# A change to a kernel

A Trainium2 kernel in raw Bass. Each change is traced through the code before it is run; then its result is given, and at the end why.

## The inputs

From the reference program:

~~~python
kernel_name = 'mk_perceiver_d1_seqx_r8_638a38'
~~~

The reference program's inputs, by name, type and shape:

~~~text
x: float32 [128, 32, 256]
ctx_1024: float32 [128, 257, 128]
L0_xattn_Wq: float32 [256, 2048]
L0_xattn_Wk: float32 [128, 2048]
L0_xattn_Wv: float32 [128, 2048]
L0_xattn_Wo: float32 [2048, 256]
L0_xattn_gq: float32 [128]
L0_xattn_gk: float32 [128]
L0_attn_mu_x: float32 [256]
L0_attn_Wx1: float32 [256, 160]
L0_attn_Wx2: float32 [5, 32, 256]
L0_attn_Wr: float32 [256, 128]
L0_attn_Ww1: float32 [256, 64]
L0_attn_Ww2: float32 [64, 128]
L0_attn_bw: float32 [128]
L0_attn_Wk: float32 [256, 128]
L0_attn_Wv: float32 [256, 256]
L0_attn_Wg: float32 [256, 256]
L0_attn_bonus: float32 [32, 4]
L0_attn_gn_w: float32 [8]
L0_attn_gn_b: float32 [8]
L0_attn_Wo: float32 [256, 256]
L0_ffn_w_gate: float32 [1024, 256]
L0_ffn_w_up: float32 [1024, 256]
L0_ffn_w_down: float32 [256, 1024]
~~~

## The kernel

This version passes the check below. Parts that the changes do not touch are left out, as marked.

~~~python
from contextlib import ExitStack
import concourse.bass as bass
from concourse import mybir
F32=mybir.dt.float32; F32R=mybir.dt.float32r; BF16=mybir.dt.bfloat16; I32=mybir.dt.int32
ACT=mybir.ActivationFunctionType; ALU=mybir.AluOpType; AX=mybir.AxisListType
P=128
def new_semaphore(nc, held, name):
    held.append(nc.alloc_semaphore(name))
    return held[-1]
def ge(eng, sem, val):
    if isinstance(val, int) and val <= 0: return
    eng.wait_ge(sem, val)
# ... lines 13 to 24 left out
def key_norms(nc, held, ctx_dram, wk_dram, rk_dram, wq_dram, wv_dram, wo_dram, wq, wk, wv, wo, wq_hi, wq_lo):
    B, SKV, C = ctx_dram.shape
    N = wk_dram.shape[1]
    H = N // P
    GROUPS = B // 4
    HALF = 4 * P
    CH = N // 2
    with ExitStack() as st:
        sb = lambda n, s, d: st.enter_context(nc.sbuf_tensor(n, s, d))
# ... lines 34 to 44 left out
        rk = [sb(f"kn_rk{i}", [P, 8 * H], F32) for i in range(2)]
# ... lines 46 to 66 left out
        def _(sp):
# ... lines 68 to 85 left out
            with sp.Fori(0, GROUPS // 2 - 1) as i:
# ... lines 87 to 89 left out
            sp.wait_ge(ct_turned, 2 * (GROUPS - 2) + 2)
            sp.dma_start(rows[0][0:B, 0, :], ctx_dram[:, 2 * P, :]).then_inc(rows_loaded[0], 16)
            for s in range(2):
                store_rk(GROUPS // 2 - 1, s)
            sp.wait_ge(step_ready, 4 * GROUPS + 4)
            sp.dma_start(rk_dram[:, :, 2 * P:2 * P + 1], rk[0][0:B, 0:H].rearrange("p (h o) -> p h o", o=1),
# ... lines 96 to 98 left out
            for s in range(2):
                sp.wait_ge(rkt_stored[s], 16 * 2 * (GROUPS // 2))
        @block.tensor
        def _(pe):
# ... lines 103 to 124 left out
            def turn_rk(g, s):
                pe.wait_ge(step_ready, 4 * g + 4)
                ge(pe, rkt_copied, g)
                pe.transpose(rk_turned[:, :], rk[s][:, :], ident[:, :]).then_inc(rkt_ready, 1)
# ... lines 129 to 142 left out
            with pe.Fori(1, GROUPS // 2 - 1) as i:
                body(i)
            i = GROUPS // 2 - 1
# ... lines 146 to 155 left out
        def _(act):
# ... lines 157 to 162 left out
            def squares(m, k, c):
                n = 8 * m + 2 * k + c
                act.wait_ge(keys_ready, n + 1)
                ge(act, ssq_ready, n - 1)
                act.activation(sq[c][:, :], keys[c][:, :], ACT.Square).then_inc(sq_ready, 1)
            def roots(g, s, sums, width=8 * H):
                act.wait_ge(ssq_ready, sums)
# ... lines 170 to 175 left out
            def body(i, first=False):
                for j in range(4):
                    split_hi(4 * i + j + 1, j + 1)
                    for k in range(4):
                        for c in range(2):
                            squares(4 * i + j, k, c)
# ... lines 182 to 192 left out
            with act.Fori(1, GROUPS // 2) as i:
                body(i)
            for c in range(2):
                squares(2 * GROUPS, 0, c)
            roots(GROUPS - 1, 1, 16 * GROUPS)
            roots(GROUPS, 0, 16 * GROUPS + 2, H)
            copy_rkt(GROUPS - 2, 0, 32 * (GROUPS // 2 - 1))
            copy_rkt(GROUPS - 1, 1, 32 * (GROUPS // 2 - 1))
        @block.vector
        def _(dve):
# ... lines 203 to 210 left out
            def sums(m, j, k, c):
                n = 8 * m + 2 * k + c
                if k == 0 and c == 0 and j % 2 == 0:
                    ge(dve, ms_ready, (m // 2 - 1) if isinstance(m, int) else sums_g[0])
                    ge(dve, root_ready, (m // 2 - 1) if isinstance(m, int) else sums_g[0])
                s = (j // 2) % 2
                t = 4 * (k % 2) + 2 * (j % 2) + k // 2
                dve.wait_ge(sq_ready, n + 1)
                dve.tensor_reduce(ssq[s][:, t * H + c * (H // 2):t * H + (c + 1) * (H // 2)],
                                  sq[c][:, :].rearrange("p (h d) -> p h d", d=P), AX.X, ALU.add).then_inc(ssq_ready, 1)
# ... lines 221 to 225 left out
            def body(i, first=False):
                for j in range(4):
# ... lines 228 to 230 left out
                    for k in range(4):
                        for c in range(2):
                            sums(4 * i + j, j, k, c)
# ... lines 234 to 239 left out
            with dve.Fori(1, GROUPS // 2) as i:
                body(i)
            for c in range(2):
                sums(2 * GROUPS, 0, 0, c)
            rough_inverse(GROUPS - 1)
            rough_inverse(GROUPS, H)
        @block.gpsimd
        def _(pool):
# ... lines 248 to 250 left out
            def inverse_root(g, s, sums, width=8 * H):
                wait_apart(pool, mark[:, 2 * s:2 * s + 1], const, (ssq_ready, sums), (step_ready, 4 * g))
                pool.tensor_scalar(ms[:, 0:width], ssq[s][:, 0:width], 1.0 / P, 1e-5, ALU.mult, ALU.add).then_inc(ms_ready, 1)
# ... lines 254 to 259 left out
                pool.tensor_scalar(step[:, 0:width], step[:, 0:width], -0.5, 1.5, ALU.mult, ALU.add).then_inc(step_ready, 1)
                pool.wait_ge(step_ready, 4 * g + 3)
                ge(pool, rkt_ready, g - 1)
                pool.tensor_tensor(rk[s][:, 0:width], step[:, 0:width], rough[:, 0:width], ALU.mult).then_inc(step_ready, 1)
# ... lines 264 to 274 left out
            with pool.Fori(1, GROUPS // 2) as i:
                for s in range(2):
                    inverse_root(2 * i + s, s, 32 * i + 16 * s + 16)
            inverse_root(GROUPS, 0, 16 * GROUPS + 2, H)
PER = 8
def query_norms(nc, held, x_dram, wq_hi, wq_lo, xT_dram, rq_dram):
    B, SQ, DIM = x_dram.shape
    N = wq_hi.shape[2]
    H = N // P
# ... lines 284 to 286 left out
    with ExitStack() as st:
        def sb(n, s, d=F32): return st.enter_context(nc.sbuf_tensor("qn_" + n, s, d))
# ... lines 289 to 311 left out
        def _(sp):
            def load(t):
                ge(sp, xln_ready, t - 3)
                sp.dma_start(x[t % 4][:, :], x_tok[t * P:(t + 1) * P, :]).then_inc(x_loaded[t % 4], 16)
            for t in range(3):
                load(t)
            for t in range(TILES):
                if t + 3 < TILES:
                    load(t + 3)
# ... lines 321 to 329 left out
        def _(pe):
            def columns(t):
                pe.wait_ge(xln_ready, t + 1)
                ge(pe, xlo_ready, t - 1)
                for a in range(2):
                    mm = pe.transpose(b_col[t % 2][:, a * P:(a + 1) * P], xln[t % 2][:, a * P:(a + 1) * P], ident[:, :])
                mm.then_inc(x_turned, 1)
# ... lines 337 to 347 left out
            columns(0)
            for t in range(TILES):
                pe.wait_ge(xhi_ready, t + 1)
                pe.wait_ge(xlo_ready, t + 1)
                for c in range(PARTS):
                    queries(t, c)
                    if c == 0 and t + 1 < TILES:
                        columns(t + 1)
        @block.scalar
        def _(act):
            def normalise(t):
                n = t % 2
                act.wait_ge(norm_ready, 3 * (t + 1))
                ge(act, x_turned, t - 1)
                act.activation(xln[n][:, :], x[t % 4][:, :], ACT.Identity, bias=shift[t % 4][:, 0:1], scale=rstd[t % 4][:, 0:1]).then_inc(xln_ready, 1)
# ... lines 363 to 373 left out
            normalise(0)
            x_hi(0)
            normalise(1)
            for t in range(TILES):
                for c in range(PARTS):
# ... lines 379 to 381 left out
                    if c == 1 and t + 2 < TILES:
                        normalise(t + 2)
        @block.vector
        def _(dve):
            def statistics(t):
                n = t % 2
                dve.wait_ge(x_loaded[t % 4], 16 * (t // 4 + 1))
                dve.bn_stats(stats[n][:, :], x[t % 4][:, :]).then_inc(stats_ready, 1)
                dve.wait_ge(stats_ready, t + 1)
                ge(dve, norm_ready, 3 * (t - 3))
                dve.bn_aggr(mv[t % 4][:, :], stats[n][:, :]).then_inc(mv_ready, 1)
# ... lines 393 to 399 left out
            def sums(t, c):
                m = PARTS * t + c
                if c == 0:
                    ge(dve, rq_ready, 2 * (t - 2) + 1)
                dve.wait_ge(qsq_ready, m + 1)
                dve.tensor_reduce(qss[t % 2][:, 4 * c:4 * c + 4], qsq[m % 4][:, :].rearrange("p (h d) -> p h d", d=P), AX.X, ALU.add)\
                    .then_inc(qss_ready, 1)
            dve.memset(mhalf[:, :], -0.5).then_inc(const_ready, 1)
            for t in range(3):
                statistics(t)
            x_lo(0)
            for t in range(TILES):
                for c in range(PARTS):
                    sums(t, c)
                    if c == 0 and t + 1 < TILES:
                        x_lo(t + 1)
                    if c == 1 and t + 3 < TILES:
                        statistics(t + 3)
        @block.gpsimd
        def _(pool):
            make_identity(pool, ident, ident_ready)
            pool.wait_ge(const_ready, 1)
            def inverse_std(t):
                n = t % 4
                pool.wait_ge(mv_ready, t + 1)
                ge(pool, xln_ready, t - 3)
                pool.tensor_scalar(varx[n][:, :], mv[n][:, 1:2], 1e-5, None, ALU.add).then_inc(norm_ready, 1)
                pool.wait_ge(norm_ready, 3 * t + 1)
                pool.tensor_tensor(rstd[n][:, :], varx[n][:, :], mhalf[:, 0:1], ALU.pow).then_inc(norm_ready, 1)
                pool.wait_ge(norm_ready, 3 * t + 2)
                pool.tensor_scalar(shift[n][:, :], mv[n][:, 0:1], rstd[n][:, 0:1], -1.0, ALU.mult, ALU.mult).then_inc(norm_ready, 1)
            def inverse_root(t):
                pool.wait_ge(qss_ready, PARTS * (t + 1))
                ge(pool, rq_ready, 2 * t)
                pool.tensor_scalar(ms[:, :], qss[t % 2][:, :], 1.0 / P, 1e-5, ALU.mult, ALU.add).then_inc(rq_ready, 1)
                pool.wait_ge(rq_ready, 2 * t + 1)
                pool.tensor_tensor(rq[:, t, :], ms[:, :], mhalf[:, :], ALU.pow).then_inc(rq_ready, 1)
            for t in range(3):
                inverse_std(t)
            for t in range(TILES):
                if t + 3 < TILES:
                    inverse_std(t + 3)
# ... lines 442 to 447 left out
def cross_attention(nc, held, x_dram, ctx_dram, wq, wk, wv, wo, qk_hi, qk_lo, vo_hi, vo_lo, gq_dram, gk_dram, rk_dram, xT_dram, rq_dram, vs_dram, ps_dram, x1_dram, weights, ident):
    B, SQ, DIM = x_dram.shape
    SKV, C = ctx_dram.shape[1:]
    N = wk.shape[1]
    H = N // P
# ... lines 453 to 459 left out
    with ExitStack() as st:
        def sb(n, s, d, stack=st): return stack.enter_context(nc.sbuf_tensor("ca_" + n, s, d))
# ... lines 462 to 565 left out
        rk = [sb(f"rk{n}", [P, 4, SKV], F32) for n in range(2)]
# ... lines 567 to 601 left out
        def live(b, n=B):
            return not isinstance(b, int) or 0 <= b < n
# ... lines 604 to 637 left out
        def _(sp):
# ... lines 639 to 643 left out
            def load_rk(b, n):
                ge(sp, sc_used, 4 * b - 4)
                for hh in range(4):
                    src = rk_dram[bass.ds(b, 1), hh:H:4, 0:SKV]
                    sp.dma_start(rk[n][hh * SQ:(hh + 1) * SQ, :, :], src.broadcast_to((SQ, 4, SKV))).then_inc(rk_loaded[n], 16)
# ... lines 649 to 873 left out
        def _(dve):
# ... lines 875 to 884 left out
            def scaled(b, bb, r, g):
# ... lines 886 to 892 left out
                dve.tensor_tensor_reduce(sc[bb % 4][:, g, :], b_sc[g % 2][:, 0:SKV], rk[n][:, g, :],
# ... lines 894 to 903 left out
            def slot(b, bb, r):
# ... lines 905 to 907 left out
                if (bb - 10) % 4 == 0:
                    Q, n = quad(bb - 10, r), (bb - 10) // 4 % 2
                    if live(Q, QUADS):
# ... lines 911 to 913 left out
                        dve.tensor_tensor(x1[n][:, :], b_out[:, 0:DIM], xres[n][:, :], ALU.add).then_inc(x1_ready, 1)
# ... lines 915 to 998 left out
def time_mixing(nc, held, x1_dram, mu_dram, wx1_dram, wx2_dram, wr_dram, ww1_dram, ww2_dram, bw_dram, wk_dram, wv_dram,
                wg_dram, bonus_dram, gw_dram, gb_dram, wo_dram, x2_dram):
    B, SQ, DIM = x1_dram.shape
    NMIX, RLO = wx2_dram.shape[0:2]
    NH, HQK = bonus_dram.shape
    DK, DV, GLO = wr_dram.shape[1], wv_dram.shape[1], ww1_dram.shape[1]
    HV = gw_dram.shape[0]
    ST = HQK * HV
    T = 4
    GROUPS = SQ // T
    TOK = T * B
    ORDER = [1, 0, 2, 3, 4]
    with ExitStack() as st:
        def sb(n, s, d=F32): return st.enter_context(nc.sbuf_tensor("tm_" + n, s, d))
# ... lines 1013 to 1017 left out
        wr, wk, wv, wg = sb("wr", [P, 2, DK]), sb("wk", [P, 2, DK]), sb("wv", [P, 2, DV]), sb("wg", [P, 2, DV])
        ww1, ww2 = sb("ww1", [P, 2, GLO]), sb("ww2", [GLO + 1, DK])
        wo = sb("wo", [P, 2, DIM])
        mu, bonus = sb("mu", [P, 2]), sb("bonus", [P, DK])
        gw, gb, eps = sb("gw", [P, 1]), sb("gb", [P, 1]), sb("eps", [P, 1])
        mhalf, vmean = sb("mhalf", [P, T]), sb("vmean", [P, 2 * NH])
        xg = [sb(f"xg{n}", [P, T, DIM]) for n in range(2)]
        xr = [sb(f"xr{n}", [P, T, DIM]) for n in range(2)]
        junk, xn = sb("junk", [P, T, DIM]), sb("xn", [P, T, DIM])
        total, nmean, ssq, rstd, shiftn = (sb(w, [P, T]) for w in ("total", "nmean", "ssq", "rstd", "shiftn"))
        varx = sb("varx", [P, T])
        xT = [sb(f"xT{n}", [P, 2, B + TOK]) for n in range(2)]
        dT, xp = sb("dT", [P, 2, TOK]), sb("xp", [P, 2, TOK])
        z, zl = sb("z", [P, TOK]), sb("zl", [RLO, TOK])
        mix = [sb(f"mix{n}", [P, TOK]) for n in range(5)]
        xm = [sb(f"xm{n}", [P, 2, TOK]) for n in range(NMIX)]
        hT = sb("hT", [GLO + 1, TOK])
        rk = [sb(f"rk{n}", [P, T, 2 * DK]) for n in range(2)]
# ... lines 1036 to 1043 stand in the diff
        var, std, ors = sb("var", [P, T * NH]), sb("std", [P, T * NH]), sb("ors", [P, T * NH])
        oT = sb("oT", [P, 2, TOK])
        x2 = [sb(f"x2{n}", [P, T, DIM]) for n in range(2)]
        b_t = [pb(f"b_t{n}") for n in range(2)]
        b_a = [pb(f"b_a{n}") for n in range(2)]
        b_o = [pb(f"b_o{n}") for n in range(2)]
        S = pb("S", ST * NH)
        w_loaded, wv_ready = sem("w_loaded"), sem("wv_ready")
        ident_ready, const_ready = sem("ident_ready"), sem("const_ready")
        xg_loaded, xr_loaded, x2_stored = ([sem(f"{w}{n}") for n in range(2)] for w in ("xg_loaded", "xr_loaded", "x2_stored"))
        sum_ready, nmean_ready, ssq_ready, norm_ready, xn_ready = (sem(n) for n in ("sum_ready", "nmean_ready", "ssq_ready", "norm_ready", "xn_ready"))
        turned, xT_ready, tail_ready, dT_ready, xp_ready = (sem(n) for n in ("turned", "xT_ready", "tail_ready", "dT_ready", "xp_ready"))
        z_filled, z_ready, mix_filled, mix_ready, xm_ready = (sem(n) for n in ("z_filled", "z_ready", "mix_filled", "mix_ready", "xm_ready"))
        h_filled, h_ready = sem("h_filled"), sem("h_ready")
        rk_filled, rk_taken, v_filled, v_taken, g_filled, sg_ready = \
            (sem(n) for n in ("rk_filled", "rk_taken", "v_filled", "v_taken", "g_filled", "sg_ready"))
        dec_ready, kv_ready, rku_ready, own_ready, ownv_ready, scan = \
            (sem(n) for n in ("dec_ready", "kv_ready", "rku_ready", "own_ready", "ownv_ready", "scan"))
# ... lines 1062 to 1064 left out
        NM, SC = 10, 4 * T
        WEIGHTS = 14 + 2 * (P // HV)
        def live(j):
            return 0 <= j < GROUPS
        def run(step):
            for j in range(GROUPS + 2):
                step(j, j % 2)
        @block.sync
        def _(sp):
            def load(j):
                ge(sp, xn_ready, j - 1)
                sp.dma_start(xg[j % 2][:, :, :], x1_dram[:, T * j:T * (j + 1), :]).then_inc(xg_loaded[j % 2], 16)
            load(0)
            load(1)
# ... lines 1079 to 1083 left out
            sp.dma_start(ww2[GLO:GLO + 1, :], bw_dram.rearrange("(a n) -> a n", a=1)).then_inc(w_loaded, 16)
            for a in range(2):
                sp.dma_start(mu[:, a:a + 1], mu_dram[a * P:(a + 1) * P].rearrange("(p a) -> p a", a=1)).then_inc(w_loaded, 16)
            sp.dma_start(bonus[:, :], bonus_dram.rearrange("(a h) k -> a (h k)", a=1).broadcast_to((P, DK))).then_inc(w_loaded, 16)
            for h in range(P // HV):
                for w, d in ((gw, gw_dram), (gb, gb_dram)):
                    sp.dma_start(w[h * HV:(h + 1) * HV, :], d.rearrange("(v a) -> v a", a=1)).then_inc(w_loaded, 16)
            def store(j):
                n = j % 2
                sp.dma_start(xr[n][:, :, :], x1_dram[:, T * j:T * (j + 1), :]).then_inc(xr_loaded[n], 16)
# ... lines 1094 to 1102 stand in the diff
        @block.tensor
        def _(pe):
            pe.wait_ge(ident_ready, 2)
            def columns(j):
                pe.wait_ge(xn_ready, j + 1)
                ge(pe, mix_ready, NM * j)
                for a in range(2):
                    for t in range(T):
                        mm = pe.transpose(b_t[a][:, t * P:(t + 1) * P], xn[:, t, a * P:(a + 1) * P], ident[:, :])
# ... lines 1112 to 1118 stand in the diff
                    mm.then_inc(z_filled, 1)
            def mixing(j, k):
                c, a = ORDER[k // 2], k % 2
                if k == 0:
                    pe.wait_ge(z_ready, 2 * (j + 1))
                    pe.wait_ge(xp_ready, 2 * (j + 1))
                ge(pe, mix_ready, NM * j + k - 1)
                w, zz = (wx2[RLO * c:RLO * (c + 1), a * P:(a + 1) * P], z[RLO * c:RLO * (c + 1), :]) if c < 4 \
                    else (wx2l[:, a * P:(a + 1) * P], zl[:, :])
# ... lines 1128 to 1133 stand in the diff
            def project(j, t):
                if t == 0:
                    pe.wait_ge(h_ready, j + 1)
                    pe.wait_ge(xm_ready, NM * j + 8)
                s = slice(t * P, (t + 1) * P)
                ge(pe, rk_taken, T * j + t)
                for k, (c, w) in enumerate(((0, wr), (2, wk))):
                    for a in range(2):
# ... lines 1142 to 1154 stand in the diff
            def turn_normed(j, n):
                pe.wait_ge(on_ready, j + 1)
                ge(pe, x2_ready, 2 * j)
                for a in range(2):
                    for t in range(T):
                        mm = pe.transpose(b_o[a][:, t * P:(t + 1) * P], o[n][:, t, a * P:(a + 1) * P], ident[:, :])
                    mm.then_inc(o_turned, 1)
            def output(j):
                pe.wait_ge(oT_ready, 2 * (j + 1))
                for t in range(T):
# ... lines 1165 to 1169 left out
            def step(j, n):
                if live(j):
                    for k in range(4):
                        mixing(j, k)
                    decay(j)
                    for k in range(4, 6):
                        mixing(j, k)
                if live(j - 2):
                    turn_normed(j - 2, n)
                if live(j):
# ... lines 1180 to 1195 stand in the diff
            low_rank(0)
# ... lines 1197 to 1209 stand in the diff
                    s = act.activation(junk[:, t, :], xg[n][:, t, :], ACT.Square, bias=nmean[:, t:t + 1], accum_out=ssq[:, t:t + 1])
                s.then_inc(ssq_ready, 1)
            def normalise(j):
                n = j % 2
                act.wait_ge(norm_ready, 3 * (j + 1))
                ge(act, turned, 2 * j)
                for t in range(T):
                    s = act.activation(xn[:, t, :], xg[n][:, t, :], ACT.Identity, bias=shiftn[:, t:t + 1], scale=rstd[:, t:t + 1])
                s.then_inc(xn_ready, 1)
            def columns(j):
                n = j % 2
                ge(act, xm_ready, NM * (j - 1))
                ge(act, dT_ready, 2 * (j - 1))
                for a in range(2):
                    act.wait_ge(turned, 2 * j + a + 1)
                    act.activation(xT[n][:, a, B:B + TOK], b_t[a][:, :], ACT.Copy).then_inc(xT_ready, 1)
                if live(j + 1):
                    act.wait_ge(xT_ready, 2 * (j + 1))
                    ge(act, dT_ready, 2 * j)
                    act.activation(xT[1 - n][:, :, 0:B], xT[n][:, :, TOK:TOK + B], ACT.Copy).then_inc(tail_ready, 1)
            def low_rank(j):
                ge(act, mix_filled, NM * j)
                for k, out in enumerate((z[:, :], zl[:, :])):
                    act.wait_ge(z_filled, 2 * j + k + 1)
                    act.activation(out, b_a[k][0:out.shape[0], :], ACT.Tanh).then_inc(z_ready, 1)
# ... lines 1235 to 1238 left out
            def take(j, n, t):
                if t == 0:
                    ge(act, scan, SC * (j - 1))
                    ge(act, ownv_ready, T * (j - 1))
                    ge(act, kv_ready, T * (j - 1))
                    ge(act, rku_ready, 2 * T * (j - 1))
                act.wait_ge(rk_filled, T * j + t + 1)
                act.activation(rk[n][:, t, :], b_a[0][:, 0:2 * DK], ACT.Copy)
                act.activation(dec[n][:, t, :], b_a[0][:, 2 * DK:3 * DK], ACT.Exp).then_inc(rk_taken, 1)
                act.wait_ge(v_filled, T * j + t + 1)
                act.activation(v[n][:, t, :], b_a[1][:, 0:DV], ACT.Copy).then_inc(v_taken, 1)
            def gates(j, n):
                ge(act, oT_ready, 2 * (j - 1))
                for f in range(2):
                    act.wait_ge(g_filled, 2 * j + f + 1)
                    act.activation(sgT[n][:, f, :], b_a[f][:, :], ACT.Silu).then_inc(sg_ready, 1)
            def step(j, n):
                if live(j - 2):
# ... lines 1257 to 1264 stand in the diff
                        act.activation(b_o[a][:, :], b_o[a][:, :], ACT.Identity, bias=gb[:, 0:1], scale=gw[:, 0:1]).then_inc(affine, 1)
                if live(j):
# ... lines 1267 to 1289 stand in the diff
            low_rank(0)
            run(step)
        @block.vector
        def _(dve):
            def shift(j):
                n = j % 2
                for a in range(2):
                    dve.wait_ge(xT_ready, 2 * j + a + 1)
                    ge(dve, tail_ready, j)
                    ge(dve, mix_ready, NM * j)
                    dve.tensor_tensor(dT[:, a, :], xT[n][:, a, 0:TOK], b_t[a][:, :], ALU.subtract).then_inc(dT_ready, 1)
                for a in range(2):
                    dve.wait_ge(dT_ready, 2 * j + a + 1)
                    ge(dve, z_filled, 2 * j)
                    dve.scalar_tensor_tensor(out=xp[:, a, :], in0=dT[:, a, :], scalar=mu[:, a:a + 1], in1=b_t[a][:, :],
                                             op0=ALU.mult, op1=ALU.add).then_inc(xp_ready, 1)
            def mixing(j, k):
                dve.wait_ge(mix_filled, NM * j + k + 1)
                ge(dve, xm_ready, NM * j + k - 4)
                dve.tensor_tensor(mix[k % 5][:, :], b_t[k % 2][:, :], dT[:, k % 2, :], ALU.mult).then_inc(mix_ready, 1)
            state = S[:, :].rearrange("p (h v k) -> p h v k", h=NH, k=HQK)
            def per_key(w):
                return w.rearrange("p (h k) -> p h k", k=HQK).unsqueeze(2).broadcast_to((P, NH, HV, HQK))
            def scan_out(j, n, t):
                c = SC * j + 4 * t
# ... lines 1315 to 1321 stand in the diff
                dve.wait_ge(scan, c + 1)
# ... lines 1323 to 1332 stand in the diff
                dve.tensor_reduce(own[:, t, :], rku[:, t, :].rearrange("p (h k) -> p h k", k=HQK), AX.X, ALU.add).then_inc(own_ready, 1)
            def variance(j):
                dve.wait_ge(osq_ready, j + 1)
                ge(dve, std_ready, j)
                dve.tensor_reduce(var[:, :], osq[:, :].rearrange("p (h v) -> p h v", v=HV), AX.X, ALU.add).then_inc(var_ready, 1)
            def inverse_root(j):
                dve.wait_ge(std_ready, j + 1)
                ge(dve, on_ready, j)
                dve.reciprocal(ors[:, :], std[:, :]).then_inc(ors_ready, 1)
            def gate(j, n):
                ge(dve, o_filled, 2 * j)
                for a in range(2):
                    dve.wait_ge(affine, 2 * j + a + 1)
                    dve.wait_ge(sg_ready, 2 * j + a + 1)
                    dve.tensor_tensor(oT[:, a, :], b_o[a][:, :], sgT[n][:, a, :], ALU.mult).then_inc(oT_ready, 1)
            def residual(j, n):
                dve.wait_ge(xr_loaded[n], 16 * (j // 2 + 1))
                ge(dve, x2_stored[n], 16 * (j // 2))
                for h in range(2):
                    dve.wait_ge(o_filled, 2 * j + h + 1)
                    dve.tensor_tensor(x2[n][:, 2 * h:2 * h + 2, :].rearrange("p t d -> p (t d)"), b_o[h][:, :],
                                      xr[n][:, 2 * h:2 * h + 2, :].rearrange("p t d -> p (t d)"), ALU.add).then_inc(x2_ready, 1)
            def step(j, n):
                now, before, back = live(j), live(j - 1), live(j - 2)
                def mixes(*ks):
# ... lines 1358 to 1399 stand in the diff
            dve.memset(S[:, :], 0.0).then_inc(const_ready, 1)
            dve.memset(xT[0][:, :, 0:B], 0.0).then_inc(const_ready, 1)
            dve.wait_ge(w_loaded, 16 * WEIGHTS)
            dve.tensor_reduce(vmean[:, :], wv[:, :, :].rearrange("p a (h v) -> p (a h) v", v=HV), AX.X, ALU.add).then_inc(wv_ready, 1)
            dve.wait_ge(wv_ready, 1)
            dve.scalar_tensor_tensor(out=wv[:, :, :].rearrange("p a (h v) -> p (a h) v", v=HV),
                                     in0=vmean[:, :].unsqueeze(2).broadcast_to((P, 2 * NH, HV)), scalar=-1.0 / HV,
                                     in1=wv[:, :, :].rearrange("p a (h v) -> p (a h) v", v=HV), op0=ALU.mult, op1=ALU.add).then_inc(wv_ready, 1)
            dve.wait_ge(const_ready, 5)
            shift(0)
            run(step)
        @block.gpsimd
# ... lines 1412 to 1422 stand in the diff
                ge(pool, xn_ready, j)
                pool.tensor_tensor(rstd[:, :], varx[:, :], mhalf[:, :], ALU.pow).then_inc(norm_ready, 1)
                pool.wait_ge(norm_ready, 3 * j + 2)
                pool.tensor_tensor(shiftn[:, :], nmean[:, :], rstd[:, :], ALU.mult).then_inc(norm_ready, 1)
            def mixing(j, n, k):
                q, a = k // 2, k % 2
                if k == 0:
                    ge(pool, g_filled, 2 * j)
                pool.wait_ge(mix_ready, NM * j + k + 1)
# ... lines 1432 to 1441 stand in the diff
                pool.tensor_tensor(rku[:, t, :], rk[n][:, t, 0:DK], rk[n][:, t, DK:2 * DK], ALU.mult).then_inc(rku_ready, 1)
                pool.wait_ge(rku_ready, 2 * (T * j + t) + 1)
# ... lines 1444 to 1451 stand in the diff
                w = o[n][:, :, :].rearrange("p t (h v) -> p (t h) v", v=HV)
                pool.tensor_tensor(w, w, ors[:, :].unsqueeze(2).broadcast_to((P, T * NH, HV)), ALU.mult).then_inc(on_ready, 1)
            def step(j, n):
                now, before, back = live(j), live(j - 1), live(j - 2)
                def mixes(*ks):
# ... lines 1457 to 1488 stand in the diff
def feed_forward(nc, held, x2_dram, wg_dram, wu_dram, wd_dram, had_dram, out_dram):
    B, SQ, DIM = x2_dram.shape
    F = wg_dram.shape[0]
    FC = F // P
    HF = F // 2
    TILES = SQ
    with ExitStack() as st:
        def sb(n, s, d=F32, stack=st): return stack.enter_context(nc.sbuf_tensor("ff_" + n, s, d))
        def pb(n, w=512, stack=st): return stack.enter_context(nc.psum_tensor("ff_" + n, [P, w], F32))
        def sem(n): return new_semaphore(nc, held, "ff_" + n)
# ... lines 1499 to 1505 left out
        with ExitStack() as sw:
# ... lines 1507 to 1529 left out
            def _(dve):
# ... lines 1531 to 1533 left out
                for n in range(3):
                    dve.wait_ge(loaded[n], 16)
                    dve.tensor_reduce(part[:, n:n + 1], w[n][:, :], AX.X, ALU.add, apply_absolute_value=True).then_inc(part_ready, 1)
# ... lines 1537 to 1549 left out
                for n in range(3):
                    dve.tensor_scalar(w[n][:, :], w[n][:, :], inv[:, n:n + 1], 1.0, ALU.mult, ALU.min).then_inc(ternary, 1)
                    dve.wait_ge(ternary, 3 * n + 1)
                    dve.tensor_scalar(w[n][:, :], w[n][:, :], -1.0, MAGIC, ALU.max, ALU.add).then_inc(ternary, 1)
                    dve.wait_ge(ternary, 3 * n + 2)
                    dve.tensor_scalar(wt[n][:, :], w[n][:, :], -MAGIC, None, ALU.add).then_inc(ternary, 1)
# ... lines 1556 to 1603 left out
        g_filled, u_filled, sg_ready, hid_ready, paired = (sem(n) for n in ("g_filled", "u_filled", "sg_ready", "hid_ready", "paired"))
# ... lines 1605 to 1612 left out
        def live(t):
            return not isinstance(t, int) or 0 <= t < TILES
# ... lines 1615 to 1625 left out
        def _(sp):
            def load(t, n):
                ge(sp, x_turned, t - 3)
                ge(sp, stats_ready, t - 3)
                sp.dma_start(x[n % 4][:, :], tile_of(x2_dram, t)).then_inc(x_loaded[n % 4], 16)
            def step(t, n):
                if live(t + 3):
                    load(t + 3, n + 3)
# ... lines 1634 to 1639 left out
            for t in range(3):
                load(t, t)
# ... lines 1642 to 1645 left out
        def _(pe):
# ... lines 1647 to 1652 left out
            def gate_up(t, n, h):
                pe.wait_ge(qT_ready, t + 1)
                ge(pe, sg_ready, 2 * t + h)
# ... lines 1656 to 1729 left out
        def _(act):
            def gate(t, n, h):
# ... lines 1732 to 1734 left out
                act.activation(sg[h][:, :], b_g[:, :], ACT.Silu, scale=cg[n % 4][:, 0:1]).then_inc(sg_ready, 1)
# ... lines 1736 to 1771 left out
        def _(dve):
            def statistics(t, n):
                dve.wait_ge(x_loaded[n % 4], 16 * ((t - n % 4) // 4 + 1) if isinstance(t, int) else 4 * (t - n % 4) + 16)
                dve.bn_stats(stats[n % 4][:, :], x[n % 4][:, :]).then_inc(stats_ready, 1)
                wait_apart(dve, cell(n % 4), None, (stats_ready, t + 1), (rstd_ready, 2 * (t - 3)))
                dve.bn_aggr(mv[n % 4][:, :], stats[n % 4][:, :]).then_inc(mv_ready, 1)
            def hidden(t, n, h):
                dve.wait_ge(sg_ready, 2 * t + h + 1)
                dve.wait_ge(u_filled, 2 * t + h + 1)
                dve.tensor_tensor(hid0[:, :] if h == 0 else b_u[:, :], sg[h][:, :], b_u[:, :], ALU.mult).then_inc(hid_ready, 1)
            def pair(t, n):
                dve.wait_ge(hid_ready, 2 * t + 2)
                ge(dve, flies, 4 * (t - 1) - 2)
                dve.tensor_tensor(fly[n % 2][:, 0:HF], hid0[:, :], b_u[:, :], ALU.add).then_inc(paired, 1)
                dve.tensor_tensor(fly[n % 2][:, HF:F], hid0[:, :], b_u[:, :], ALU.subtract).then_inc(paired, 1)
            def step(t, n):
                if live(t - 1):
                    hidden(t - 1, n - 1, 0)
                if live(t):
                    c, m = QN * t, n % 4
                    dve.wait_ge(y_filled, t + 1)
                    dve.tensor_reduce(amax[m][:, :], rot, AX.X, ALU.max, apply_absolute_value=True).then_inc(quant, 1)
# ... lines 1794 to 1805 left out
                if live(t + 2) and live(t):
                    statistics(t + 2, n + 2)
                if live(t - 3):
                    c, m, k = SM * (t - 3), (n - 3) % 2, (n - 3) % 4
                    dve.wait_ge(h_filled, t - 2)
                    dve.tensor_reduce(amax2[m][:, :], b_h[:, :], AX.X, ALU.max, apply_absolute_value=True).then_inc(small, 1)
# ... lines 1812 to 1818 left out
                if live(t - 4):
# ... lines 1820 to 1824 left out
                    dve.scalar_tensor_tensor(out=out[m][:, :], in0=delta, scalar=cd[m][:, 0:1], in1=xr[m][:, :],
                                             op0=ALU.mult, op1=ALU.add).then_inc(out_ready, 1)
            statistics(0, 0)
            statistics(1, 1)
            run(dve, step)
        @block.gpsimd
        def _(pool):
            const = mhalf[0:1, 0:1]
            def butterflies(t, n):
# ... lines 1834 to 1836 left out
                for q, (dst, apart) in enumerate(((mid[m], FC // 4), (flown[m], FC // 8))):
# ... lines 1838 to 1840 left out
                    for k, op in enumerate((ALU.add, ALU.subtract)):
# ... lines 1842 to 1844 left out
            def inverse_std(t, n):
                wait_apart(pool, cell(4 + n % 4), const, (mv_ready, t + 1), (quant, QN * (t - 4) + 4))
                pool.tensor_scalar(rstd[n % 4][:, 0:1], mv[n % 4][:, 1:2], EPS, None, ALU.add).then_inc(rstd_ready, 1)
                pool.wait_ge(rstd_ready, 2 * t + 1)
                pool.tensor_tensor(rstd[n % 4][:, 1:2], rstd[n % 4][:, 0:1], mhalf[:, :], ALU.pow).then_inc(rstd_ready, 1)
            def step(t, n):
# ... lines 1851 to 1853 left out
                if live(t + 2) and live(t):
                    inverse_std(t + 2, n + 2)
            inverse_std(0, 0)
            inverse_std(1, 1)
            run(pool, step)
def perceiver_layer(nc, x, ctx, wq, wk, wv, wo, gq, gk, mu, wx1, wx2, wr, ww1, ww2, bw, twk, twv, twg, bonus, gn_w, gn_b, two,
                    w_gate, w_up, w_down, hadamard, out):
    B, SQ, DIM = x.shape
    heads = wk.shape[1] // P
    rk = nc.dram_tensor("key_norms", [B, heads, (ctx.shape[1] + 3) // 4 * 4], F32).ap()
# ... lines 1864 to 1871 left out
    with ExitStack() as st:
# ... lines 1873 to 1879 left out
        with ExitStack() as sq:
            wq_hi, wq_lo = (sq.enter_context(nc.sbuf_tensor(n, [P, 2, N], F32R)) for n in ("wq_hi", "wq_lo"))
            key_norms(nc, held, ctx, wk, rk, wq, wv, wo, wq_raw, wk_raw, wv_raw, wo_raw, wq_hi, wq_lo)
            query_norms(nc, held, x, wq_hi, wq_lo, xT, rq)
        cross_attention(nc, held, x, ctx, wq_raw, wk_raw, wv_raw, wo_raw, qk_hi, qk_lo, vo_hi, vo_lo, gq, gk, rk, xT, rq, vs, ps, x1, weights, ident)
# ... lines 1885 to 1913 left out
~~~

## The check

Each version is built for the chip and then run in the instruction-level simulator with its race detector on. The run must end, and the outputs must be finite and agree with the reference within bounds. A version can fail by a data race, a semaphore race, a deadlock, NaN or inf, wrong values, a read of memory that it has not written, or a refusal by the build. The simulator fills memory that was never written with NaN and refuses most reads of bytes that still belong to an earlier tile.

## Change 1, to the kernel above

~~~diff
--- before.py
+++ after.py
@@ -1036,8 +1036,8 @@
         dec = [sb(f"dec{n}", [P, T, DK]) for n in range(2)]
         v = [sb(f"v{n}", [P, T, DV]) for n in range(2)]
         sgT = [sb(f"sgT{n}", [P, 2, TOK]) for n in range(2)]
-        prod = [sb(f"prod{n}", [P, NH, HV, HQK + 1]) for n in range(2)]
-        kv = [sb(f"kv{n}", [P, NH, HV, HQK]) for n in range(2)]
+        prod = [sb(f"prod{n}", [P, NH, HV, HQK + 1]) for n in range(T)]
+        kv = [sb(f"kv{n}", [P, NH, HV, HQK]) for n in range(T)]
         rku, own = sb("rku", [P, T, DK]), sb("own", [P, T, NH])
         o = [sb(f"o{n}", [P, T, DV]) for n in range(2)]
         osq = sb("osq", [P, T * DV])
@@ -1094,9 +1094,10 @@
                 sp.wait_ge(x2_ready, 2 * (j + 1))
                 sp.dma_start(x2_dram[:, T * j:T * (j + 1), :], x2[n][:, :, :]).then_inc(x2_stored[n], 16)
             load(2)
+            load(3)
             for j in range(GROUPS):
-                if j + 3 < GROUPS:
-                    load(j + 3)
+                if j + 4 < GROUPS:
+                    load(j + 4)
                 store(j)
             for n in range(2):
                 sp.wait_ge(x2_stored[n], 16 * (GROUPS // 2))
@@ -1112,7 +1113,8 @@
                     mm.then_inc(turned, 1)
             def low_rank(j):
                 pe.wait_ge(xp_ready, 2 * (j + 1))
-                ge(pe, sg_ready, 2 * j)
+                ge(pe, rk_taken, T * j)
+                ge(pe, v_taken, T * j)
                 for k, (m0, m1) in enumerate(((0, P), (P, NMIX * RLO))):
                     for a in range(2):
                         mm = pe.matmul(b_a[k][0:m1 - m0, :], wx1[:, a, m0:m1], xp[:, a, :], start=(a == 0), stop=(a == 1))
@@ -1128,6 +1130,7 @@
                 pe.matmul(b_t[a][:, :], w, zz, start=True, stop=True).then_inc(mix_filled, 1)
             def decay(j):
                 pe.wait_ge(xm_ready, NM * j + 2)
+                ge(pe, sg_ready, 2 * j - 1)
                 for a in range(2):
                     mm = pe.matmul(b_a[0][0:GLO, :], ww1[:, a, :], xm[1][:, a, :], start=(a == 0), stop=(a == 1))
                 mm.then_inc(h_filled, 1)
@@ -1142,13 +1145,18 @@
                         pe.matmul(b_a[0][:, k * DK:(k + 1) * DK], xm[c][:, a, s], w[:, a, :], start=(a == 0), stop=(a == 1))
                 pe.matmul(b_a[0][:, 2 * DK:3 * DK], hT[:, s], ww2[:, :], start=True, stop=True).then_inc(rk_filled, 1)
                 ge(pe, v_taken, T * j + t)
+                if t == 0:
+                    ge(pe, sg_ready, 2 * j)
                 for a in range(2):
                     mm = pe.matmul(b_a[1][:, 0:DV], xm[3][:, a, s], wv[:, a, :], start=(a == 0), stop=(a == 1))
                 mm.then_inc(v_filled, 1)
             def gates(j):
                 pe.wait_ge(xm_ready, NM * (j + 1))
                 for f in range(2):
-                    pe.wait_ge(rk_taken if f == 0 else v_taken, T * (j + 1))
+                    if live(j + 1):
+                        pe.wait_ge(z_ready, 2 * (j + 1) + f + 1)
+                    else:
+                        pe.wait_ge(rk_taken if f == 0 else v_taken, T * (j + 1))
                     for a in range(2):
                         mm = pe.matmul(b_a[f][:, :], wg[:, a, f * P:(f + 1) * P], xm[4][:, a, :], start=(a == 0), stop=(a == 1))
                     mm.then_inc(g_filled, 1)
@@ -1180,16 +1188,16 @@
                     for k in range(6, NM):
                         mixing(j, k)
                     project(j, 0)
+                if live(j) and live(j + 1):
+                    columns(j + 1)
                 if live(j - 2):
                     output(j - 2)
                 if live(j):
-                    if live(j + 1):
-                        columns(j + 1)
                     for t in range(1, T):
                         project(j, t)
+                    if live(j + 1):
+                        low_rank(j + 1)
                     gates(j)
-                if live(j + 1):
-                    low_rank(j + 1)
             columns(0)
             pe.wait_ge(w_loaded, 16 * WEIGHTS)
             pe.wait_ge(wv_ready, 2)
@@ -1197,13 +1205,15 @@
             run(step)
         @block.scalar
         def _(act):
-            def statistics(j):
+            def sums(j):
                 n = j % 2
                 act.wait_ge(xg_loaded[n], 16 * (j // 2 + 1))
                 ge(act, nmean_ready, j)
                 for t in range(T):
                     s = act.activation(junk[:, t, :], xg[n][:, t, :], ACT.Copy, accum_out=total[:, t:t + 1])
                 s.then_inc(sum_ready, 1)
+            def squares(j):
+                n = j % 2
                 act.wait_ge(nmean_ready, j + 1)
                 ge(act, norm_ready, 3 * j)
                 for t in range(T):
@@ -1257,8 +1267,12 @@
                     act.wait_ge(var_ready, j - 1)
                     ge(act, ors_ready, j - 2)
                     act.activation(std[:, :], var[:, :], ACT.Sqrt, bias=eps[:, 0:1], scale=1.0 / HV).then_inc(std_ready, 1)
+                if live(j + 2):
+                    sums(j + 2)
                 if live(j):
                     decay(j)
+                if live(j + 2):
+                    squares(j + 2)
                 if live(j - 2):
                     for a in range(2):
                         act.wait_ge(o_turned, 2 * (j - 2) + a + 1)
@@ -1267,23 +1281,24 @@
                     take(j, n, 0)
                     if live(j + 1):
                         columns(j + 1)
-                    for t in range(1, T):
+                    take(j, n, 1)
+                    if live(j + 2):
+                        normalise(j + 2)
+                    for t in range(2, T):
                         take(j, n, t)
+                    if live(j + 1):
+                        low_rank(j + 1)
                     act.wait_ge(rk_taken, T * (j + 1))
                     act.activation(dec[n][:, :, :], dec[n][:, :, :], ACT.Exp, scale=-1.0).then_inc(dec_ready, 1)
                     gates(j, n)
-                if live(j + 1):
-                    low_rank(j + 1)
-                if live(j + 2):
-                    statistics(j + 2)
-                    normalise(j + 2)
                 if live(j - 1):
                     act.wait_ge(scan, SC * (j - 1) + SC - 1)
                     ge(act, var_ready, j - 1)
                     act.activation(osq[:, :], o[1 - n][:, :, :].rearrange("p t d -> p (t d)"), ACT.Square).then_inc(osq_ready, 1)
             act.wait_ge(const_ready, 5)
             for j in range(2):
-                statistics(j)
+                sums(j)
+                squares(j)
                 normalise(j)
                 if j == 0:
                     columns(0)
@@ -1315,7 +1330,7 @@
                 if t == 0:
                     dve.wait_ge(dec_ready, j + 1)
                 ge(dve, scan, c)
-                dve.tensor_tensor(prod[t % 2][:, :, :, 0:HQK], state, per_key(rk[n][:, t, 0:DK]), ALU.mult).then_inc(scan, 1)
+                dve.tensor_tensor(prod[t][:, :, :, 0:HQK], state, per_key(rk[n][:, t, 0:DK]), ALU.mult).then_inc(scan, 1)
                 dve.tensor_tensor(state, state, per_key(dec[n][:, t, :]), ALU.mult).then_inc(scan, 1)
             def scan_in(j, n, t):
                 c = SC * j + 4 * t
@@ -1323,10 +1338,10 @@
                 dve.wait_ge(ownv_ready, T * j + t + 1)
                 if t == 0:
                     ge(dve, o_turned, 2 * (j - 1))
-                dve.tensor_reduce(o[n][:, t, :].rearrange("p (h v) -> p h v", v=HV), prod[t % 2][:, :, :, :], AX.X, ALU.add).then_inc(scan, 1)
+                dve.tensor_reduce(o[n][:, t, :].rearrange("p (h v) -> p h v", v=HV), prod[t][:, :, :, :], AX.X, ALU.add).then_inc(scan, 1)
                 dve.wait_ge(scan, c + 2)
                 dve.wait_ge(kv_ready, T * j + t + 1)
-                dve.tensor_tensor(state, state, kv[t % 2][:, :, :, :], ALU.add).then_inc(scan, 1)
+                dve.tensor_tensor(state, state, kv[t][:, :, :, :], ALU.add).then_inc(scan, 1)
             def own_weight(j, t):
                 dve.wait_ge(rku_ready, 2 * (T * j + t + 1))
                 ge(dve, ownv_ready, T * (j - 1) + t + 1)
@@ -1358,42 +1373,41 @@
                     for k in ks:
                         if now:
                             mixing(j, k)
-                if before:
-                    scan_out(j - 1, 1 - n, 0)
+                def out(t):
+                    if before:
+                        scan_out(j - 1, 1 - n, t)
+                def into(t):
+                    if before:
+                        scan_in(j - 1, 1 - n, t)
                 if back:
                     variance(j - 2)
                 mixes(0, 1)
-                if before:
-                    scan_in(j - 1, 1 - n, 0)
+                out(0)
+                mixes(2, 3)
                 if back:
                     inverse_root(j - 2)
-                mixes(2, 3)
-                if before:
-                    scan_out(j - 1, 1 - n, 1)
+                into(0)
                 mixes(4, 5)
-                if before:
-                    scan_in(j - 1, 1 - n, 1)
-                mixes(6, 7)
-                if before:
-                    scan_out(j - 1, 1 - n, 2)
-                mixes(8, 9)
+                out(1)
+                mixes(6, 7, 8, 9)
                 if back:
                     gate(j - 2, n)
-                if before:
-                    scan_in(j - 1, 1 - n, 2)
+                into(1)
                 if now and live(j + 1):
                     shift(j + 1)
-                if before:
-                    scan_out(j - 1, 1 - n, 3)
+                out(2)
                 if now:
                     own_weight(j, 0)
+                into(2)
                 if back:
                     residual(j - 2, n)
-                if before:
-                    scan_in(j - 1, 1 - n, 3)
+                out(3)
                 if now:
-                    for t in range(1, T):
-                        own_weight(j, t)
+                    own_weight(j, 1)
+                    own_weight(j, 2)
+                into(3)
+                if now:
+                    own_weight(j, 3)
             dve.memset(mhalf[:, :], -0.5).then_inc(const_ready, 1)
             dve.memset(eps[:, :], 1e-5).then_inc(const_ready, 1)
             dve.memset(hT[GLO:GLO + 1, :], 1.0).then_inc(const_ready, 1)
@@ -1412,11 +1426,12 @@
         def _(pool):
             make_identity(pool, ident, ident_ready)
             pool.wait_ge(const_ready, 5)
-            def statistics(j):
+            def mean(j):
                 pool.wait_ge(sum_ready, j + 1)
                 ge(pool, ssq_ready, j)
                 ge(pool, norm_ready, 3 * j)
                 pool.tensor_scalar(nmean[:, :], total[:, :], -1.0 / DIM, None, ALU.mult).then_inc(nmean_ready, 1)
+            def inverse_std(j):
                 pool.wait_ge(ssq_ready, j + 1)
                 pool.tensor_scalar(varx[:, :], ssq[:, :], 1.0 / DIM, 1e-5, ALU.mult, ALU.add).then_inc(norm_ready, 1)
                 pool.wait_ge(norm_ready, 3 * j + 1)
@@ -1432,10 +1447,10 @@
                 pool.tensor_tensor(xm[ORDER[q]][:, a, :], mix[k % 5][:, :], xT[n][:, a, B:B + TOK], ALU.add).then_inc(xm_ready, 1)
             def outer(j, n, t):
                 pool.wait_ge(v_taken, T * j + t + 1)
-                ge(pool, scan, SC * j + 4 * (t - 1) if t > 1 else SC * (j - 1) + 4 * (t + 3))
+                ge(pool, scan, SC * (j - 1) + 4 * (t + 1))
                 k_t = rk[n][:, t, DK:2 * DK].rearrange("p (h k) -> p h k", k=HQK).unsqueeze(2).broadcast_to((P, NH, HV, HQK))
                 v_t = v[n][:, t, :].rearrange("p (h v) -> p h v", v=HV).unsqueeze(3).broadcast_to((P, NH, HV, HQK))
-                pool.tensor_tensor(kv[t % 2][:, :, :, :], k_t, v_t, ALU.mult).then_inc(kv_ready, 1)
+                pool.tensor_tensor(kv[t][:, :, :, :], k_t, v_t, ALU.mult).then_inc(kv_ready, 1)
             def own_products(j, n, t):
                 pool.wait_ge(rk_taken, T * j + t + 1)
                 ge(pool, own_ready, T * (j - 1) + t + 1)
@@ -1444,8 +1459,8 @@
                 pool.tensor_tensor(rku[:, t, :], rku[:, t, :], bonus[:, :], ALU.mult).then_inc(rku_ready, 1)
             def own_values(j, n, t):
                 pool.wait_ge(own_ready, T * j + t + 1)
-                ge(pool, scan, SC * j + 4 * (t - 2) + 3 if t > 1 else SC * (j - 1) + 4 * (t + 2) + 3)
-                pool.tensor_tensor(prod[t % 2][:, :, :, HQK], v[n][:, t, :].rearrange("p (h v) -> p h v", v=HV),
+                ge(pool, scan, SC * (j - 1) + 4 * t + 3)
+                pool.tensor_tensor(prod[t][:, :, :, HQK], v[n][:, t, :].rearrange("p (h v) -> p h v", v=HV),
                                    own[:, t, :].unsqueeze(2).broadcast_to((P, NH, HV)), ALU.mult).then_inc(ownv_ready, 1)
             def normed(j, n):
                 pool.wait_ge(ors_ready, j + 1)
@@ -1457,32 +1472,33 @@
                     for k in ks:
                         if now:
                             mixing(j, n, k)
-                if before:
-                    own_values(j - 1, 1 - n, 0)
-                    own_values(j - 1, 1 - n, 1)
                 mixes(0, 1, 2, 3)
                 if back:
                     normed(j - 2, n)
-                mixes(4)
-                if before:
-                    outer(j - 1, 1 - n, 2)
-                    own_values(j - 1, 1 - n, 2)
-                mixes(5, 6, 7)
+                mixes(4, 5)
+                if live(j + 2):
+                    mean(j + 2)
+                mixes(6, 7, 8, 9)
+                if live(j + 2):
+                    inverse_std(j + 2)
+                if now:
+                    own_products(j, n, 0)
                 if before:
                     outer(j - 1, 1 - n, 3)
                     own_values(j - 1, 1 - n, 3)
-                mixes(8, 9)
                 if now:
-                    own_products(j, n, 0)
                     own_products(j, n, 1)
                     outer(j, n, 0)
                     own_products(j, n, 2)
+                    outer(j, n, 1)
                     own_products(j, n, 3)
-                    outer(j, n, 1)
-                if live(j + 2):
-                    statistics(j + 2)
+                    own_values(j, n, 0)
+                    own_values(j, n, 1)
+                    outer(j, n, 2)
+                    own_values(j, n, 2)
             for j in range(2):
-                statistics(j)
+                mean(j)
+                inverse_std(j)
             run(step)
 MAGIC = 12582912.0
 EPS = 1e-5
~~~

### Trace

1. The hunks, in order.
- `prod` and `kv` go from 2 buffers to `T` = 4.
- The SP queue adds `load(3)`, and the loop loads `j + 4`.
- PE `low_rank` waits on `rk_taken` and `v_taken` at `T * j` in place of `sg_ready` 2j. `decay` gains `sg_ready` 2j-1, and `project(j,0)` gains `sg_ready` 2j before its V matmul. `gates` waits on `z_ready` when a next group exists.
- The PE step moves `columns(j+1)` before `output(j-2)`, and `low_rank(j+1)` before `gates(j)`.
- ACT splits statistics into `sums` and `squares`, spreads them over the step, and moves `low_rank(j+1)` before the exp and `gates`.
- DVE indexes `prod[t]` and `kv[t]` and reorders its step.
- Pool splits into `mean` and `inverse_std`, changes the `scan` thresholds of `outer` and `own_values`, and reorders.

2. Space. `S` is allocated as `ST * NH` in PSUM beside six `pb` banks, so `NH*HV*HQK` is at most 1024 floats. One `kv` is then about 4 KiB and one `prod` about 5 KiB, a growth of roughly 18 KiB. With B = 128 and DIM = 256, the other `tm_` buffers come to roughly 150 KiB. The new total is near 185 KiB against about 208 KiB. Outer allocations are partly left out, so this is an estimate with a wide margin. PSUM is unchanged.

3. Bank `b_a[0]` in group j. Its users on PE are decay(j), the rk part of project(j,0..3), low_rank(j+1) k=0, gates(j) f=0, then decay(j+1).
- `low_rank(j+1)` waits for `rk_taken` 4(j+1), so take(j,3) has read the bank.
- `gates(j)` f=0 waits `z_ready` 2(j+1)+1, which is the k=0 Tanh of group j+1. For j=0 that is 3: `low_rank(0)` gave 1 and 2, so 3 is the right one.
- `decay(j+1)` waits `sg_ready` 2(j+1)-1 = 2j+1, the f=0 Silu of gates(j).
- Project follows `h_ready`.
- Every handover closes.

4. Bank `b_a[1]`. Its users are V(j,0..3), low_rank(j+1) k=1, gates(j) f=1, V(j+1,0). The waits are `v_taken` 4(j+1), `z_ready` 2(j+1)+2 and `sg_ready` 2(j+1). For j=0, V(1,0) waits 2, which is both Silus of group 0. The last group takes the else branch with `rk_taken` and `v_taken` 4·GROUPS. No PE write meets an ACT read.

5. `z` and `xp`. ACT `low_rank(j+1)` keeps `mix_filled` NM(j+1), so mixing(j) no longer reads `z`. Shift(j+1) waits `z_filled` 2(j+1), so low_rank(j) has read `xp`. Bank `b_t`: columns(j+1) keeps `mix_ready` NM(j+1), and mixing(j+1,0) waits `xp_ready` 2(j+2). Both are in order.

6. Does pool reuse `kv[t]` too early? DVE raises `scan` to c+1 and c+2 in `scan_out`, and to c+3 (reduce of `prod`) and c+4 (add of `kv`) in `scan_in`, with c = 16j+4t. The order out0, into0, out1, into1, and so on is kept. `outer(j,t)` waits 16(j-1)+4(t+1), the add of (j-1,t). For j=1, t=2 it is 12, right. For j=0 it is at most 0, or 0 at t=3, and `ge` returns on a buffer never used before.

7. `prod[t]` last column. `own_values(j,t)` waits 16(j-1)+4t+3, the reduce of (j-1,t): 3 at j=1, t=0, and 15 at t=3. DVE rewrites columns 0:HQK only after `scan` reaches c, past the old reduce. The count for `scan_in` is `ownv_ready` 4j+t+1. Pool issues own_values (j-1,3), then (j,0), (j,1), (j,2), so the count matches t. The same holds for `kv_ready`, which follows outer(j-1,3), outer(j,0), outer(j,1), outer(j,2). Group 7's t=3 comes in step 8, where `before` holds.

8. `rk`, `v` and `dec` reuse. take(j,0) waits `scan` 16(j-1), `ownv_ready` 4(j-1), `kv_ready` 4(j-1) and `rku_ready` 8(j-1). All include the (j-2,3) work that pool does in step j-1. `own[:, t]` is guarded by `ownv_ready` 4(j-1)+t+1. For t=3 it is own_values(j-1,3), issued in pool's step j before own_products(j,1).

9. Statistics buffers. `sums(j+2)` overwrites `total` after `nmean_ready` j+2. `mean` overwrites `nmean` after `ssq_ready` j+2 and `norm_ready` 3(j+2). `squares` waits `nmean_ready` j+3 and `norm_ready` 3(j+2) for `ssq`. `rstd` waits `xn_ready` j+2, and `shiftn` follows it through `norm_ready`. Normalise(j+2) waits `turned` 2(j+2), so `xn` of group j+1 is consumed. All hold. Successive uses of `junk` are separated by the trip to pool.

10. Could SP now deadlock, since ACT demands `xg` of j+2 at the head of step j? load(j+2) is issued in SP iteration j-2, behind store(j-3), which waits for residual(j-3) in DVE step j-1. That step does not need ACT's step j. load(j+2) itself needs `xn_ready` j+1, normalise(j) in ACT step j-2. Early, `load(3)` needs `xn_ready` 2, the prologue's normalise(1), and that needs columns(0) and `norm_ready` 6, both from the prologue. Two loads in flight on one `xg_loaded[n]` cannot occur, as the wait implies the older was consumed.

11. Cycle search over step j.
- ACT squares(j+2) needs pool mean after mixes 4,5. Those need DVE into(0) of j-1, whose `ownv_ready` 4(j-1)+1 came in pool step j-1, and PE mixing 4,5 after decay(j), whose `sg_ready` 2j-1 is from ACT step j-1. Pool's normed(j-2) needs `std`, at ACT's head, and DVE inverse_root after mixes 2,3.
- ACT decay(j) is ahead of squares, so `h_ready` comes.
- Pool inverse_std needs squares(j+2), nothing later.
- PE output(j-2) needs DVE gate(j-2), behind mixes 6..9, and ACT affine, ahead of take 0.
- ACT normalise(j+2) follows take(j,1), which PE provides after output. Its `turned` 2(j+2) comes from PE columns(j+1), placed earlier.

12. Later in the step. PE low_rank(j+1) needs DVE shift(j+1), behind into(1) only. It needs ACT take(j,3), which precedes ACT low_rank(j+1), and that frees PE gates(j). DVE own_weight(j,1), own_weight(j,2) need own_products(j,1), own_products(j,2), behind outer(j-1,3), own_values(j-1,3) and outer(j,0), whose waits include `own_ready` from step j-1, `v_taken` from ACT's takes and `scan` 16(j-1)+4. own_weight(j,3) sits behind outer(j,1), needing `scan` 16(j-1)+8, already issued. Pool own_values(j,2) needs 16(j-1)+11 from into(2), before own_weight(j,2). No edge points back.

13. The `o` buffer: `scan_in(j-1)` waits `o_turned` 2(j-2), covering group j-3, the previous user. `osq(j-1)` waits `scan` 16(j-1)+15, the last reduce. `sgT[n]` is rewritten after `oT_ready` 2(j-1), which is gate(j-2). `xT` is guarded by `xm_ready` and `dT_ready` as printed.

14. Forecast. No fault was found. The riskiest new access is gates(j) writing `b_a[f]` straight after low_rank(j+1), closed by `pe.wait_ge(z_ready, 2 * (j + 1) + f + 1)`, with the return path closed by `sg_ready` 2j-1 in `decay`. The arithmetic is unchanged, so values should match. The lines left out (ACT decay, the end of output) are the residual uncertainty.

Verdict before the run: it passes the check (chance of passing: 92 in 100).

### Result

The version passed the check. It also gave the right result on a Trainium2 chip.

## Why change 1 passed

A near version deadlocked:

~~~text
DeadlockException: Deadlock detected!
simulate(): machine quiescent with 5 timeline(s) still parked — deadlock:
  Core 0: ACT waits for SP, SP waits for DVE, DVE waits for ACT.
  The program has branches, so an instruction said to be still to come may never run.
  Core 0: ACT is stuck at I-15649 (EventSemaphore, just before kernel.py:1212): tm_xg_loaded0 (Sem104) is 32 and must be >= 48. SP I-14590 (DMACopy, kernel.py:1076) would add 16, but comes 1 instruction after I-14588, where SP is stuck; 1 more instruction would add to it.
[cut]
~~~

From that version to this one:

~~~diff
--- before.py
+++ after.py
@@ -1095,7 +1095,8 @@
                 sp.dma_start(x2_dram[:, T * j:T * (j + 1), :], x2[n][:, :, :]).then_inc(x2_stored[n], 16)
             load(2)
+            load(3)
             for j in range(GROUPS):
-                if j + 3 < GROUPS:
-                    load(j + 3)
+                if j + 4 < GROUPS:
+                    load(j + 4)
                 store(j)
             for n in range(2):
~~~

The easiest break is ACT's new `sums(j + 2)`, which now stands at the head of step j, before the `affine` work of group j-2. It needs `xg_loaded`. With `load(j + 3)` in the SP loop, load(j+2) is queued behind store(j-2). That store needs `x2_ready` from residual(j-2), which follows gate(j-2) on DVE. The gate waits for `affine`, which ACT raises only after `sums(j + 2)`.

The near version's message fits step 2. `tm_xg_loaded0` at 32 means groups 0 and 2 are loaded, and 48 is what `sums(4)` asks. The missing 16 come from load(4), I-14590, with SP stuck at I-14588, likely store(0)'s wait on `x2_ready`. DVE's wait is not printed; `affine` is the likely one.

With `load(3)` up front and `load(j + 4)` in the loop, load(4) precedes store(0). In general load(j+2) sits behind store(j-3) only, and residual(j-3) needs ACT's step j-1. In the kernel before the change, `statistics(j + 2)` stood at the end of ACT's step, after `affine`, so the shorter prefetch sufficed. The rule comes from the code's queue order, and the message confirms it.

The trace in hindsight. The forecast was right. Step 10 decided it: it named ACT's early demand for `xg` and placed load(j+2) behind store(j-3) only. Step 14 then ranks the `b_a[f]` write of gates as riskiest, although the near version's run shows the load order mattered.

Step 8 is false in "All include the (j-2,3) work that pool does in step j-1": `scan` is raised by DVE, and `rku_ready` for (j-2,3) comes from Pool's step j-2. Only `kv_ready` and `ownv_ready` fit.

Step 12 is false in "behind into(1) only": shift(j+1) also follows mixes 0 to 9 and gate(j-2), which needs `affine`. Step 11's order covers that.

Step 2 rested on an estimated total; the build settles it. The pass also settles step 14's doubt over left-out lines.

To carry over. When a consumer of a prefetched buffer moves earlier in its engine's step, check which stores stand ahead of its load on the in-order issuing queue, and whether any of them needs work that the consumer's engine does later in that same step.
